# A change to a kernel

A Trainium2 kernel in raw Bass. Each change is traced through the code before it is run; then its result is given, and at the end why.

## The inputs

From the reference program:

~~~python
kernel_name = 'mk_xattn_ffn_d1_seqx_r2_a729a8'
~~~

The reference program's inputs, by name, type and shape:

~~~text
x: float32 [8, 1024, 512]
ctx_768: float32 [8, 64, 384]
L0_xattn_Wq: float32 [512, 512]
L0_xattn_bq: float32 [512]
L0_xattn_Wk: float32 [384, 512]
L0_xattn_bk: float32 [512]
L0_xattn_Wv: float32 [384, 512]
L0_xattn_bv: float32 [512]
L0_xattn_Wo: float32 [512, 512]
L0_xattn_bo: float32 [512]
L0_ffn_W1: float32 [512, 2048]
L0_ffn_b1: float32 [2048]
L0_ffn_quantum_phases: float32 [2048]
L0_ffn_quantum_weights_real: float32 [2048]
L0_ffn_quantum_weights_imag: float32 [2048]
L0_ffn_W2: float32 [2048, 512]
L0_ffn_b2: float32 [512]
~~~

## The kernel

This version passes the check below. Parts that the changes do not touch are left out, as marked.

~~~python
from contextlib import ExitStack
import math
import numpy as np
import concourse.bass as bass
from concourse import mybir
F32 = mybir.dt.float32
F32R = mybir.dt.float32r
I32 = mybir.dt.int32
ALU = mybir.AluOpType
ACT = mybir.ActivationFunctionType
AX_X = mybir.AxisListType.X
P = 128
BANKS, BANK = 8, 512
B, N, C = 8, 1024, 512
HEADS, KEYS, CK = 16, 64, 384
FF = 2048
D = C // HEADS
SCALE = float(D) ** -0.5
CLAMP = 10000.0
EPS = 1e-5
TOK = 512
TILES = B * N // TOK
TPB = N // TOK
NB = TOK // P
KC = C // P
KK = CK // P
HG = P // D
GROUPS = TILES * KC
GB = TPB * KC
SG = HG * KEYS
PAIRS = HG // 2
# ... lines 32 to 40 left out
LAG_B = 3
SCORE_BUFS = 3
STAGE = 2
ACTS = LAG_B + 1
XBUFS = 2
O_BUFS = 7
# ... lines 47 to 53 stand in the diff
        self.engine, self.seen = engine, {}
    def __call__(self, sem, value):
        if value > self.seen.get(id(sem), 0):
            self.engine.wait_ge(sem, value)
            self.seen[id(sem)] = value
# ... lines 59 to 61 left out
def plan_phase_a():
# ... lines 63 to 65 left out
    for i in range(STEPS_A):
        late = i - LAG_A
        if i < GROUPS:
            order.append(("s", i))
        if 0 <= late < GROUPS:
            order += [("pt", late * PAIRS + j) for j in range(PAIRS)]
        if i + 1 < GROUPS:
            order.append(("q", i + 1))
            if i % KC == KC - 2 and i + 2 < GROUPS:
# ... lines 75 to 79 left out
        if 0 <= late < GROUPS:
            order.append(("o", late))
        if i == GROUPS:
# ... lines 83 to 101 left out
def xattn_ffn(nc, x, ctx_768, wq, bq, wk, bk, wv, bv, wo, bo, w1, b1, phases, w_real, w_imag, w2, b2,
              out, x1_dram, v_dram, u_dram):
    x_rows = x.rearrange("b (t n p) c -> (b t) p n c", n=NB, p=P)
    x1_rows = x1_dram.rearrange("(t n p) c -> t p n c", n=NB, p=P)
    out_rows = out.rearrange("b (t n p) c -> (b t) p n c", n=NB, p=P)
    stack = ExitStack()
    with stack:
        def sem(name):
            return stack.enter_context(nc.semaphore(name))
        def sems(name, n):
            return [sem(f"{name}{i}") for i in range(n)]
        def sbuf(where, name, shape, dt=F32):
            return where.enter_context(nc.sbuf_tensor(name, shape, dt))
        ident = sbuf(stack, "ident", [P, P])
        ones = sbuf(stack, "ones", [P, 1])
        stage = sbuf(stack, "stage", [P, STAGE, C])
        bo_row = sbuf(stack, "bo_row", [P, C])
        shift_rows = sbuf(stack, "shift_rows", [P, 2, NB])
        x_sb = [sbuf(stack, f"x_sb{i}", [P, NB, C]) for i in range(XBUFS)]
        xt_hi = sbuf(stack, "xt_hi", [P, KC, TOK], F32R)
# ... lines 122 to 130 stand in the diff
        red = sbuf(stack, "red", [P, 8, FC])
        u_shift = sbuf(stack, "u_shift", [P, FC])
        gain = sbuf(stack, "gain", [P, FC])
        squares = sbuf(stack, "squares", [P, 2 * GROUPS])
        not_nan = sbuf(stack, "not_nan", [P, 2 * GROUPS])
        row_ok = sbuf(stack, "row_ok", [P, 1])
        ok_count = sbuf(stack, "ok_count", [1, 1], I32)
        start = ExitStack()
        wk_sb = sbuf(start, "wk_sb", [P, KK, C])
        wv_sb = sbuf(start, "wv_sb", [P, KK, C])
        ctxt = sbuf(start, "ctxt", [P, KK, B * KEYS])
        bv_row = sbuf(start, "bv_row", [P, C])
        first = ExitStack()
        ctx_sb = sbuf(first, "ctx_sb", [P, B // 2, CK])
        first.close()
        v_sb = sbuf(start, "v_sb", [P, B // 2, C])
        start.close()
        assert 2 * KK * C + KK * B * KEYS + C + (B // 2) * C <= 2 * HALF1 * C
        w1a_hi = sbuf(stack, "w1a_hi", [P, HALF1, KC, P], F32R)
        w1a_lo = sbuf(stack, "w1a_lo", [P, HALF1, KC, P], F32R)
        pa = ExitStack()
        wq_hi = sbuf(pa, "wq_hi", [P, KC, C], F32R)
        wq_lo = sbuf(pa, "wq_lo", [P, KC, C], F32R)
        kt = sbuf(pa, "kt", [P, KC, B * KEYS])
        k_masked = sbuf(pa, "k_masked", [P, HG, KEYS])
        kbd_hi = sbuf(pa, "kbd_hi", [P, KC, SG], F32R)
        kbd_lo = sbuf(pa, "kbd_lo", [P, KC, SG], F32R)
# ... lines 158 to 166 stand in the diff
        vbd_hi = sbuf(pa, "vbd_hi", [P, KC, PAIRS, P], F32R)
        vbd_lo = sbuf(pa, "vbd_lo", [P, KC, PAIRS, P], F32R)
        mask_v = sbuf(pa, "mask_v", [P, PAIRS, P])
        prob = sbuf(pa, "prob", [P, SCORE_BUFS, NB * HG, KEYS])
        halves = sbuf(pa, "halves", [P, NB * HG, KEYS // 2])
        top = sbuf(pa, "top", [P, 2, NB * HG])
        total = sbuf(pa, "total", [P, 2, NB * HG])
        inv = sbuf(pa, "inv", [P, 2, NB * HG])
        pt_hi = sbuf(pa, "pt_hi", [P, PAIRS, TOK], F32R)
        pt_lo = sbuf(pa, "pt_lo", [P, PAIRS, TOK], F32R)
        o_hi = sbuf(pa, "o_hi", [P, O_BUFS, TOK], F32R)
        o_lo = sbuf(pa, "o_lo", [P, O_BUFS, TOK], F32R)
        wo_hi = sbuf(pa, "wo_hi", [P, KC, C], F32R)
        wo_lo = sbuf(pa, "wo_lo", [P, KC, C], F32R)
        res = sbuf(pa, "res", [P, NB, C])
        u_sb = sbuf(pa, "u_sb", [B, C])
        vm_hi, vm_lo = (o[:, O_BUFS - 1, :].rearrange("p (k r b) -> p k r b", k=KC, b=B) for o in (o_hi, o_lo))
        pa.close()
        pb = ExitStack()
        turns = sbuf(pb, "turns", [P, 2, TOK])
        frac = sbuf(pb, "frac", [P, 2, TOK])
        hid = sbuf(pb, "hid", [P, 2, TOK])
        act_hi = sbuf(pb, "act_hi", [P, ACTS, TOK], F32R)
# ... lines 190 to 196 stand in the diff
        w2_lo = sbuf(pb, "w2_lo", [P, FC, C], F32R)
        pb.close()
        psum = stack.enter_context(nc.psum_tensor("psum", [P, BANKS, BANK], F32))
        order_a, order_b = plan_phase_a(), plan_phase_b()
        S_BANKS = NB * SG // BANK
        RING_A, RING_B = list(range(S_BANKS, BANKS)), list(range(NB))
        KT0_BANK = BANKS - 1
        Y_BANK = NB
        bank_of, before, held = {}, {}, {}
# ... lines 206 to 210 left out
        held.update({n: ("s", GROUPS - 1) for n in range(S_BANKS)})
# ... lines 212 to 215 left out
        const_ready = sem("const_ready")
        bq_in = sem("bq_in")
        ctx_in, kw_in, vw_in, bias_in, par_in, b2_in = (sem(n) for n in (
            "ctx_in", "kw_in", "vw_in", "bias_in", "par_in", "b2_in"))
        ctxt_psum, ctxt_done = sem("ctxt_psum"), sem("ctxt_done")
        kt_psum, kt_done = sem("kt_psum"), sem("kt_done")
        vn_psum, vn_done, vn_stored = sem("vn_psum"), sem("vn_done"), sem("vn_stored")
        bq_scaled = sem("bq_scaled")
        vm_psum, vm_done, vm_hi_done, vm_lo_done = (sem(n) for n in ("vm_psum", "vm_done", "vm_hi_done", "vm_lo_done"))
        u_psum, u_done, u_stored = sem("u_psum"), sem("u_done"), sem("u_stored")
        par_step, par_sin, par_done = sem("par_step"), sem("par_sin"), sem("par_done")
        x_in = sems("x_in", XBUFS)
        res_in = sems("res_in", NB)
        x1_stored = sems("x1_stored", NB)
        out_stored = sems("out_stored", XBUFS)
        wqo_in = sems("wqo_in", 2 * KC)
# ... lines 232 to 238 stand in the diff
        x_biased, x1_whole = sem("x_biased"), sem("x1_whole")
        xt_psum, xt_hi_done, xt_lo_done = sem("xt_psum"), sem("xt_hi_done"), sem("xt_lo_done")
        q_psum, q_hi_done, q_lo_done = sem("q_psum"), sem("q_hi_done"), sem("q_lo_done")
        k_masked_done, kbd_hi_done, kbd_lo_done = sem("k_masked_done"), sem("kbd_hi_done"), sem("kbd_lo_done")
        v_masked_done, vbd_hi_done, vbd_lo_done = sem("v_masked_done"), sem("vbd_hi_done"), sem("vbd_lo_done")
        s_psum, clip_done, square_done = sem("s_psum"), sem("clip_done"), sem("square_done")
        top_done, shift_done, exp_done = sem("top_done"), sem("shift_done"), sem("exp_done")
        total_done, inv_done, prob_done = sem("total_done"), sem("inv_done"), sem("prob_done")
# ... lines 247 to 253 stand in the diff
        wave_done, act_hi_done, act_lo_done = sem("wave_done"), sem("act_hi_done"), sem("act_lo_done")
        f_psum, y2_done = sem("f_psum"), sem("y2_done")
        freed_by = {"xt": xt_lo_done, "q": q_full_done, "pt": pt_lo_done, "o": o_lo_done, "y": y_done, "h": hid_done,
                    "v": vn_done, "k": kt_done, "m": vm_done, "u": u_done, "s": square_done}
        ups = {"s": S_BANKS}
        chunks = [(wq[k * P:(k + 1) * P, :], wq_hi[:, k, :], wq_lo[:, k, :], SCALE) for k in range(KC)]
        chunks += [(wo[k * P:(k + 1) * P, :], wo_hi[:, k, :], wo_lo[:, k, :], 1.0) for k in range(KC)]
        UNSTAGED = len(chunks)
        raw_q = prob[:].rearrange("p s h k -> p (s h k)")
        chunks += [(w1[f], w1a_hi[:, f], w1a_lo[:, f], 1.0) for f in range(HALF1)]
        CHUNKS_A = len(chunks)
        w2_chunk, w1_chunk = {}, {f: 2 * KC + f for f in range(HALF1)}
        for f in range(FC):
            w2_chunk[f] = len(chunks)
            chunks.append((w2[f * P:(f + 1) * P, :], w2_hi[:, f, :], w2_lo[:, f, :], 1.0))
            if f < FC - HALF1:
                w1_chunk[HALF1 + f] = len(chunks)
                chunks.append((w1[HALF1 + f], w1b_hi[:, f], w1b_lo[:, f], 1.0))
        def staged(c):
            if c < KC:
                return raw_q[:, c * C:(c + 1) * C], wqo_in[c], 16
# ... lines 275 to 277 left out
            return stage[:, n % STAGE, :], stage_in[n % STAGE], 16 * (n // STAGE + 1)
        def like(flat, ap):
            return flat.rearrange("p (k m) -> p k m", m=P) if len(ap.shape) == 3 else flat
        def split_hi(act, need, c):
            raw, loaded, value = staged(c)
            _, hi, _, scale = chunks[c]
            need(loaded, value)
            act.activation(hi, like(raw, hi), ACT.Copy, scale=scale).then_inc(w_hi_done, 1)
        def split_lo(dve, need, c):
            raw, loaded, value = staged(c)
            _, hi, lo, scale = chunks[c]
            need(loaded, value)
            need(w_hi_done, c + 1)
            dve.scalar_tensor_tensor(out=lo, in0=like(raw, lo), scalar=scale, in1=hi.bitcast(F32), op0=ALU.mult,
                                     op1=ALU.subtract).then_inc(w_lo_done, 1)
        def x_tile(T):
            return x_sb[T % XBUFS], x_in[T % XBUFS], 16 * (T // XBUFS + 1)
        def normalised(T):
            return x_sb[T % XBUFS] if T < TILES else xn
        def load_values(queue, need, b):
            need(vn_stored, 16 * (b // 2 + 1))
            if b >= 2:
                need(v_masked_done, KC * (b - 1))
# ... lines 301 to 316 stand in the diff
            return (b, at) if at < KC and 0 < b < B else None
        def next_values(i):
            b, at = divmod(i if i >= GB else i - 1, GB)
            return (b, at) if at < KC and 0 <= b < B else None
        def blocks_of(part):
            return range(part * NB // 2, (part + 1) * NB // 2)
        def residual(dve, need, t):
            tile = x_sb[t % XBUFS]
            need(x_biased, NB * (t + 1))
            need(f_psum, FC * (t + 1))
            for n in range(NB):
                dve.tensor_tensor(tile[:, n, :], psum[:, Y_BANK + n, :], tile[:, n, :], ALU.add).then_inc(y2_done, 1)
        block = stack.enter_context(nc.Block())
        @block.sync
        def _(sp):
            need = Waits(sp)
            def load_x(t):
                if t >= XBUFS:
                    need(xt_psum, KC * (t - XBUFS + 1))
                sp.dma_start(x_sb[t % XBUFS][:], x_rows[t]).then_inc(x_in[t % XBUFS], 16)
            def load_chunk(c):
                raw, loaded, _ = staged(c)
                if c >= UNSTAGED + STAGE:
                    need(w_lo_done, c - STAGE + 1)
                sp.dma_start(like(raw, chunks[c][1]), chunks[c][0]).then_inc(loaded, 16)
            def load_res(n):
                t, blk = divmod(n, NB)
                if n >= NB:
                    need(x1_stored[blk], 16 * (n // NB))
                else:
                    need(w_lo_done, UNSTAGED)
                sp.dma_start(res[:, blk, :], x_rows[t][:, blk, :]).then_inc(res_in[blk], 16)
            load_x(0)
            sp.dma_start(ctx_sb[:], ctx_768.rearrange("(n b) k c -> (b k) n c", b=2)).then_inc(ctx_in, 16)
            sp.dma_start(wk_sb[:], wk.rearrange("(k p) c -> p k c", p=P)).then_inc(kw_in, 16)
            for c in range(KC):
                load_chunk(c)
            sp.dma_start(wv_sb[:], wv.rearrange("(k p) c -> p k c", p=P)).then_inc(vw_in, 16)
# ... lines 355 to 357 left out
            def store_values(n):
                need(vn_done, n + 1)
                sp.dma_start(v_dram[2 * n:2 * n + 2].rearrange("b k c -> (b k) c"), v_sb[:, n, :])\
                    .then_inc(vn_stored, 16)
            store_values(0)
            for b in range(2):
                load_values(sp, need, b)
            for c in range(UNSTAGED, UNSTAGED + STAGE):
# ... lines 366 to 368 left out
            for n in range(1, B // 2):
# ... lines 370 to 373 left out
            sp.dma_start(u_dram, u_sb[:]).then_inc(u_stored, 16)
            for n in range(TILES * NB):
                t, blk = divmod(n, NB)
                need(y_done, n + 1)
                sp.dma_start(x1_rows[t][:, blk, :], res[:, blk, :]).then_inc(x1_stored[blk], 16)
                if 0 < n < TILES * NB - NB + 1:
                    load_res(n + NB - 1)
                if blk == 1 and t + 4 < TILES:
                    load_x(t + 4)
                if blk == 2 and t % TPB == 0 and t // TPB + 2 < B:
# ... lines 384 to 389 stand in the diff
                load_chunk(c)
            for t in range(TILES):
                slot = t % XBUFS
                need(y2_done, NB * (t + 1))
# ... lines 394 to 399 stand in the diff
            need(u_stored, 16)
        @block.gpsimd
        def _(pool):
            need = Waits(pool)
            made = 0
            def const(instruction):
                nonlocal made
                made += 1
# ... lines 408 to 414 stand in the diff
            const(pool.memset(pick[:], 1.0 / KEYS))
            const(pool.affine_select(out=ident[:], in_=ident[:], compare_op=ALU.not_equal, fill=1.0, base=0,
                                     pattern=[[-1, P]], channel_multiplier=1))
            const(pool.affine_select(out=mask_k[:], in_=mask_k[:], compare_op=ALU.is_ge, fill=0.0, base=0,
                                     pattern=[[-D, HG]], channel_multiplier=1))
            for half in range(2):
                rows = slice(half * KEYS, (half + 1) * KEYS)
                const(pool.affine_select(out=mask_v[rows], in_=mask_v[rows], compare_op=ALU.is_ge, fill=0.0,
                                         base=-D * half, pattern=[[-2 * D, PAIRS], [1, P]], channel_multiplier=0))
                const(pool.memset(pick[rows, 1 - half:2 - half], 0.0))
            const(pool.affine_select(out=mask_k[:], in_=mask_k[:], compare_op=ALU.is_ge, fill=0.0, base=D - 1,
                                     pattern=[[D, HG]], channel_multiplier=-1))
            for half in range(2):
                rows = slice(half * KEYS, (half + 1) * KEYS)
                const(pool.affine_select(out=mask_v[rows], in_=mask_v[rows], compare_op=ALU.is_ge, fill=0.0,
                                         base=D * half + D - 1, pattern=[[2 * D, PAIRS], [-1, P]],
# ... lines 431 to 450 stand in the diff
                need(bias_in, 48)
                pool.tensor_tensor(tile[:, n, :], tile[:, n, :], bo_row[:], ALU.add).then_inc(x1_whole, 1)
            def add_last_bias(t, n):
                tile, loaded, value = x_tile(TILES + t)
                need(xn_done, TILES + t + 1)
                need(x1_whole, NB * t + n + 1)
                need(b2_in, 16)
                pool.tensor_tensor(tile[:, n, :], tile[:, n, :], b2_row[:], ALU.add).then_inc(x_biased, 1)
            def mask_keys(b, g):
# ... lines 460 to 466 left out
                pool.tensor_tensor(k_masked[:], kt[:, g, b * KEYS:(b + 1) * KEYS].unsqueeze(1).to_broadcast([P, HG, KEYS]),
                                   mask_k[:].unsqueeze(2).to_broadcast([P, HG, KEYS]), ALU.mult)\
                    .then_inc(k_masked_done, 1)
            def mask_values(b, g):
# ... lines 471 to 474 left out
                pool.tensor_tensor(v_masked[:], v_in[:, b % 2, g * P:(g + 1) * P].unsqueeze(1).to_broadcast([P, PAIRS, P]),
                                   mask_v[:], ALU.mult).then_inc(v_masked_done, 1)
            def q_to_lo(i):
                need(q_hi_done, i + 1)
                pool.tensor_tensor(q_lo[:, i % 2, :], q_full[:], q_hi[:, i % 2, :].bitcast(F32), ALU.subtract)\
                    .then_inc(q_lo_done, 1)
            def add_halves(i):
# ... lines 482 to 484 left out
                rows = prob[:, i % SCORE_BUFS]
                pool.tensor_tensor(halves[:], rows[:, :, 0:KEYS // 2], rows[:, :, KEYS // 2:KEYS], ALU.add)\
                    .then_inc(halves_done, 1)
            def shift(i):
                need(top_done, i + 1)
                rows = prob[:, i % SCORE_BUFS]
                pool.tensor_tensor(rows, rows, top[:, i % 2, :].unsqueeze(2).to_broadcast([P, NB * HG, KEYS]),
                                   ALU.subtract).then_inc(shift_done, 1)
            def normalise(i):
                need(inv_done, i + 1)
                rows = prob[:, i % SCORE_BUFS]
                pool.tensor_tensor(rows, rows, inv[:, i % 2, :].unsqueeze(2).to_broadcast([P, NB * HG, KEYS]),
                                   ALU.mult).then_inc(prob_done, 1)
            rsqrt(0)
            mask_keys(0, 0)
            q_to_lo(0)
            for i in range(GROUPS + 1):
# ... lines 502 to 507 stand in the diff
                    mask_keys(*next_keys(i - 1))
                if next_values(i - 1):
                    mask_values(*next_values(i - 1))
                if i:
                    normalise(i - 1)
                if i < GROUPS:
# ... lines 514 to 544 stand in the diff
                for f in range(FC):
                    j = t * FC + f
                    need(whole_done, j + 1)
                    pool.tensor_tensor(frac[:, j % 2, :], turns[:, j % 2, :], frac[:, j % 2, :], ALU.subtract)\
                        .then_inc(frac_done, 1)
                    if t + 1 < TILES:
                        if f in (LN_AT, LN_AT + 1):
                            for n in blocks_of(f - LN_AT):
                                add_output_bias(t + 1, n)
                        if f == LN_AT + 3:
                            rsqrt(TILES + t + 1)
                        if f in (LN_AT + 6, LN_AT + 7):
                            for n in blocks_of(f - LN_AT - 6):
                                add_last_bias(t + 1, n)
        @block.scalar
        def _(act):
# ... lines 561 to 563 left out
            for dst, src in ((bv_row, bv), (bo_row, bo)):
                act.dma_start(dst[:], src.partition_broadcast(P)).then_inc(bias_in, 16)
# ... lines 566 to 571 left out
            def xt_to_hi(n):
                T, k = divmod(n, KC)
                need(xt_psum, n + 1)
                if 0 < T < TILES:
                    need(q_psum, KC * T)
                elif T == TILES:
                    need(q_psum, GROUPS)
                elif T > TILES:
                    need(h_psum, FC * (T - TILES))
                act.activation(xt_hi[:, k, :], bank(("xt", n)), ACT.Copy).then_inc(xt_hi_done, 1)
            def layer_rows(T, blocks):
                tile, loaded, value = x_tile(T)
# ... lines 584 to 590 stand in the diff
                    last = act.activation(normalised(T)[:, n, :], tile[:, n, :], ACT.Identity, bias=shift_rows[:, T % 2, n:n + 1],
                                          scale=rstd[:, T % 2, n:n + 1])
                last.then_inc(xn_done if NB - 1 in blocks else xn_half, 1)
            def q_to_hi(i):
# ... lines 595 to 598 left out
                act.activation(q_full[:], bank(("q", i)), ACT.Identity, bias=bq_sb[:, i % KC:i % KC + 1])\
                    .then_inc(q_full_done, 1)
                if i >= 2:
                    need(s_psum, S_BANKS * (i - 1))
                need(q_full_done, i + 1)
                act.activation(q_hi[:, i % 2, :], q_full[:], ACT.Copy).then_inc(q_hi_done, 1)
            def keys_to_hi(b, g):
                need(k_masked_done, b * KC + g + 1)
                if b:
                    need(s_psum, S_BANKS * ((b - 1) * GB + GB - KC + g + 1))
# ... lines 609 to 617 left out
            layer_rows(0, range(NB))
            need(bias_in, 48)
            need(kt0_psum, KC)
            for g in range(KC):
                act.activation(kt[:, g, 0:KEYS], psum[:, KT0_BANK, g * KEYS:(g + 1) * KEYS], ACT.Identity,
# ... lines 623 to 625 left out
                split_hi(act, need, k)
            keys_to_hi(0, 0)
            q_to_hi(0)
# ... lines 629 to 635 stand in the diff
                        need(clip_done, n + 1)
                        scores = psum[:, n % S_BANKS, :]
                        act.activation(scores, scores, ACT.Square, accum_out=squares[:, n:n + 1])\
                            .then_inc(square_done, 1)
                if late >= 0:
                    for n in range(late * PAIRS, (late + 1) * PAIRS):
# ... lines 642 to 647 stand in the diff
                    keys_to_hi(*next_keys(i - 1))
                if next_values(i - 1):
                    values_to_hi(*next_values(i - 1))
                if i + 1 < GROUPS:
                    q_to_hi(i + 1)
                if i < GROUPS:
                    need(shift_done, i + 1)
                    rows = prob[:, i % SCORE_BUFS]
                    act.activation(rows, rows, ACT.Exp).then_inc(exp_done, 1)
                for k in (range(2) if i == 0 else range(i + 1, i + 2) if i < KC - 1 else ()):
                    need(kt_psum, k + 1)
                    act.activation(kt[:, k, KEYS:], bank(("k", k))[:, KEYS:], ACT.Identity, bias=bk_sb[:, k:k + 1])\
# ... lines 660 to 665 left out
                if i == M_STEP + 1:
                    need(vm_done, 1)
                    act.activation(vm_hi, v_mean[:].unsqueeze(2).to_broadcast([P, KC, P // B, B]), ACT.Copy)\
                        .then_inc(vm_hi_done, 1)
                if g == KC - 1 and 1 <= t <= HALF1:
                    need(vm_psum, 1)
                    need(vn_stored, 16 * (B // 2))
                    split_hi(act, need, UNSTAGED + t - 1)
                if late >= 0:
                    need(o_psum, late + 1)
                    if late == O_BUFS - 1:
                        need(u_psum, 1)
                    if late >= O_BUFS:
# ... lines 679 to 691 stand in the diff
            def finish(j):
                need(frac_done, j + 1)
                act.activation(frac[:, j % 2, :], frac[:, j % 2, :], ACT.Sin, scale=SIN_SCALE).then_inc(sin_done, 1)
                need(wave_done, j + 1)
                if j >= ACTS:
                    need(f_psum, j - ACTS + 1)
                act.activation(act_hi[:, j % ACTS, :], hid[:, j % 2, :], ACT.Relu).then_inc(act_hi_done, 1)
            need(s_psum, S_BANKS * GROUPS)
            for j in range(TILES * FC):
                t, f = divmod(j, FC)
# ... lines 702 to 714 left out
                if t + 1 < TILES and f in (LN_AT + 4, LN_AT + 5):
                    layer_rows(TILES + t + 1, blocks_of(f - LN_AT - 4))
# ... lines 717 to 722 left out
        def _(dve):
# ... lines 724 to 736 left out
            def layer_stats(T, blocks):
                tile, loaded, value = x_tile(T)
                need(loaded, value)
                if T >= 2:
                    need(shift_rows_done, T - 1)
                for n in blocks:
                    if T >= TILES:
                        need(x1_whole, NB * (T - TILES) + n + 1)
                    dve.bn_stats(stats[:, T % 2, n, :], tile[:, n, :]).then_inc(stats_raw, 1)
                if NB - 1 in blocks:
                    need(stats_raw, NB * (T + 1))
# ... lines 748 to 753 stand in the diff
                dve.tensor_tensor(xt_lo[:, k, :], bank(("xt", n)), xt_hi[:, k, :].bitcast(F32), ALU.subtract)\
                    .then_inc(xt_lo_done, 1)
            theta, w_re, w_im, bias1 = (par[:, n, :] for n in range(4))
            def phases_reduced():
                need(par_in, 64)
                def reduce_phase(dst, src, tmp):
                    par_scalar(tmp, src, 1.0 / TWO_PI, ROUND, ALU.mult, ALU.add)
                    par_scalar(tmp, tmp, ROUND, None, ALU.subtract)
                    par_tensor(dst, tmp, -PI_A, src, ALU.mult, ALU.add)
                    par_tensor(dst, tmp, -PI_B, dst, ALU.mult, ALU.add)
                    par_tensor(dst, tmp, -PI_C, dst, ALU.mult, ALU.add)
                reduce_phase(red[:, 1, :], theta, red[:, 0, :])
                par_scalar(red[:, 2, :], red[:, 1, :], math.pi / 2, None, ALU.add)
# ... lines 767 to 770 left out
                assert steps == PAR_REDUCED
                par_tensor(red[:, 2, :], bias1, 0.1, red[:, 1, :], ALU.mult, ALU.add)
                par_scalar(u_shift[:], red[:, 2, :], 1.0 / TWO_PI, None, ALU.mult)
            def phases_gain():
                need(par_sin, 1)
                par_tensor(red[:, 0, :], red[:, 6, :], 1.0, w_re, ALU.mult, ALU.mult)
                par_tensor(red[:, 2, :], red[:, 5, :], 1.0, w_im, ALU.mult, ALU.mult)
# ... lines 778 to 783 stand in the diff
            def keys_to_lo(b, g):
                need(kbd_hi_done, b * KC + g + 1)
# ... lines 786 to 791 left out
            def values_rows(n):
                need(vn_psum, n + 1)
                need(bias_in, 48)
                dve.tensor_tensor(v_sb[:, n, :], bank(("v", n)), bv_row[:], ALU.add).then_inc(vn_done, 1)
            def x1_block(n):
                blk = n % NB
                need(res_in[blk], 16 * (n // NB + 1))
                need(y_psum, n + 1)
                dve.tensor_tensor(res[:, blk, :], bank(("y", n)), res[:, blk, :], ALU.add).then_inc(y_done, 1)
# ... lines 801 to 809 left out
            for i in range(STEPS_A):
                t, g = divmod(i, KC)
                late = i - LAG_A
                if 1 <= late <= GROUPS:
                    o_to_lo(late - 1)
                if 1 <= i <= GROUPS:
# ... lines 816 to 818 left out
                    dve.reduce_sum(total[:, (i - 1) % 2, :], halves[:], AX_X).then_inc(total_done, 1)
                    need(total_done, i)
                    dve.reciprocal(inv[:, (i - 1) % 2, :], total[:, (i - 1) % 2, :]).then_inc(inv_done, 1)
                if i == GROUPS:
                    need(square_done, S_BANKS * GROUPS)
                    dve.tensor_tensor(not_nan[:], squares[:], squares[:], ALU.is_equal).then_inc(nan_step, 1)
                    need(nan_step, 1)
                    dve.tensor_reduce(row_ok[:], not_nan[:], AX_X, ALU.min).then_inc(nan_step, 1)
                if i < GROUPS:
                    if i >= SCORE_BUFS:
                        need(pt_psum, PAIRS * (i - SCORE_BUFS + 1))
                    for n in range(S_BANKS * i, S_BANKS * (i + 1)):
                        need(s_psum, n + 1)
                        half = n % S_BANKS
                        rows = NB * HG // S_BANKS
                        dve.tensor_scalar(prob[:, i % SCORE_BUFS, half * rows:(half + 1) * rows, :]
                                          .rearrange("p h k -> p (h k)"), psum[:, half, :], CLAMP, -CLAMP,
                                          ALU.min, ALU.max).then_inc(clip_done, 1)
                    need(clip_done, S_BANKS * (i + 1))
# ... lines 838 to 843 stand in the diff
                        dve.tensor_tensor(pt_lo[:, n % PAIRS, :], bank(("pt", n)), pt_hi[:, n % PAIRS, :].bitcast(F32),
                                          ALU.subtract).then_inc(pt_lo_done, 1)
# ... lines 846 to 851 left out
                for T, n in layer_norm_slot(i):
                    layer_stats(T, range(n, n + 1))
# ... lines 854 to 856 left out
                if 1 <= i < B // 2:
# ... lines 858 to 860 left out
                if i == M_STEP:
                    need(vm_psum, 1)
                    dve.tensor_copy(v_mean[:], bank(("m", 0))[:, 0:KC * B].rearrange("p (k b) -> p k b", b=B))\
                        .then_inc(vm_done, 1)
                if i == M_STEP + 1:
                    need(vm_hi_done, 1)
                    need(vm_done, 1)
                    dve.tensor_tensor(vm_lo, v_mean[:].unsqueeze(2).to_broadcast([P, KC, P // B, B]),
                                      vm_hi.bitcast(F32), ALU.subtract).then_inc(vm_lo_done, 1)
                if i == U_STEP:
                    need(u_psum, 1)
                    dve.tensor_copy(u_sb[:], bank(("u", 0))[0:B, :]).then_inc(u_done, 1)
                if g == KC - 1 and 1 <= t <= HALF1:
                    need(vm_psum, 1)
                    need(vn_stored, 16 * (B // 2))
                    split_lo(dve, need, UNSTAGED + t - 1)
                if i == 3 * KC + 1:
                    phases_reduced()
# ... lines 879 to 888 stand in the diff
                need(sin_done, j + 1)
                need(hid_done, j + 1)
                f = j % FC
                dve.scalar_tensor_tensor(out=hid[:, j % 2, :], in0=frac[:, j % 2, :], scalar=gain[:, f:f + 1],
                                         in1=hid[:, j % 2, :], op0=ALU.mult, op1=ALU.add).then_inc(wave_done, 1)
                need(act_hi_done, j + 1)
# ... lines 895 to 900 stand in the diff
                if f == LAG_B - 1 and t > 0:
                    residual(dve, need, t - 1)
# ... lines 903 to 905 left out
                dve.tensor_scalar(frac[:, j % 2, :], turns[:, j % 2, :], ROUND, ROUND, ALU.add, ALU.subtract)\
# ... lines 907 to 913 left out
                    phase_a_over(need)
                for c in later_chunks(j):
# ... lines 916 to 921 stand in the diff
        def _(pe):
            need = Waits(pe)
            def product(o, stationary, moving, first=True, last=True):
                (a_hi, a_lo), (b_hi, b_lo) = stationary, moving
                for n, (a, b_) in enumerate(((a_hi, b_hi), (a_hi, b_lo), (a_lo, b_hi))):
                    m = pe.matmul(o, a, b_, start=first and n == 0, stop=last and n == 2)
# ... lines 928 to 932 left out
            need(const_ready, CONSTS)
            need(ctx_in, 16)
            for k in range(KK):
                for n in range(B // 2):
# ... lines 937 to 939 left out
            def kt0(_):
                need(kw_in, 16)
                for g in range(KC):
                    for k in range(KK):
                        m = pe.matmul(psum[:, KT0_BANK, g * KEYS:(g + 1) * KEYS], wk_sb[:, k, g * P:(g + 1) * P],
                                      ctxt[:, k, 0:KEYS], start=k == 0, stop=k == KK - 1)
                    m.then_inc(kt0_psum, 1)
            def k_(g):
                bank_free(("k", g))
                for k in range(KK):
                    m = pe.matmul(bank(("k", g))[:, KEYS:], wk_sb[:, k, g * P:(g + 1) * P], ctxt[:, k, KEYS:],
# ... lines 951 to 961 left out
            def m_(_):
                need(vn_done, B // 2)
                bank_free(("m", 0))
                for n in range(B // 2):
                    for g in range(KC):
                        m = pe.matmul(bank(("m", 0))[:, g * B + 2 * n:g * B + 2 * n + 2], v_sb[:, n, g * P:(g + 1) * P],
                                      pick[:], start=True, stop=True)
                m.then_inc(vm_psum, 1)
            def u(_):
# ... lines 971 to 977 left out
            def nan(_):
                need(nan_step, 2)
                pe.matmul(psum[0:1, 0, 0:1], row_ok[:], ones[:], start=True, stop=True).then_inc(nan_psum, 1)
            def xt(n):
                T, k = divmod(n, KC)
                need(xn_done, T + 1)
                bank_free(("xt", n))
                for blk in range(NB):
                    m = pe.transpose(bank(("xt", n))[:, blk * P:(blk + 1) * P], normalised(T)[:, blk, k * P:(k + 1) * P],
                                     ident[:])
                m.then_inc(xt_psum, 1)
            def q(i):
                t, g = divmod(i, KC)
# ... lines 991 to 998 left out
            def s(i):
                t, g = divmod(i, KC)
                need(q_lo_done, i + 1)
                need(kbd_lo_done, (t // TPB) * KC + g + 1)
                per_bank = BANK // SG
                for blk in range(NB):
                    half, at = divmod(blk, per_bank)
                    if i:
                        need(square_done, S_BANKS * (i - 1) + half + 1)
                    toks = slice(blk * P, (blk + 1) * P)
                    m = product(psum[:, half, at * SG:(at + 1) * SG], (q_hi[:, i % 2, toks], q_lo[:, i % 2, toks]),
                                (kbd_hi[:, g, :], kbd_lo[:, g, :]))
                    if at == per_bank - 1:
                        m.then_inc(s_psum, 1)
            def pt(n):
                i, j = divmod(n, PAIRS)
                need(prob_done, i + 1)
                bank_free(("pt", n))
                for blk in range(NB):
# ... lines 1018 to 1030 left out
            def y(n):
                t, blk = divmod(n, NB)
# ... lines 1033 to 1040 left out
                m.then_inc(y_psum, 1)
# ... lines 1042 to 1070 left out
def kernel(x, ctx_768, L0_xattn_Wq, L0_xattn_bq, L0_xattn_Wk, L0_xattn_bk, L0_xattn_Wv, L0_xattn_bv, L0_xattn_Wo,
# ... lines 1072 to 1092 left out
    x1_dram = nc.dram_tensor("x1_dram", (B * N, C), F32, kind="Internal").ap()
    v_dram = nc.dram_tensor("v_dram", (B, KEYS, C), F32, kind="Internal").ap()
    u_dram = nc.dram_tensor("u_dram", (B, C), F32, kind="Internal").ap()
# ... lines 1096 to 1098 left out
~~~

## The check

Each version is built for the chip and then run in the instruction-level simulator with its race detector on. The run must end, and the outputs must be finite and agree with the reference within bounds. A version can fail by a data race, a semaphore race, a deadlock, NaN or inf, wrong values, a read of memory that it has not written, or a refusal by the build. The simulator fills memory that was never written with NaN and refuses most reads of bytes that still belong to an earlier tile.

## Change 1, to the kernel above

~~~diff
--- before.py
+++ after.py
@@ -47,7 +47,8 @@
 M_STEP, U_STEP = 4, 6
 STEPS_A = GROUPS + LAG_A + NB
 LN_AT = 7
-CONSTS = 15
+GUARDED = TILES - 2
+CONSTS = 14
 PAR_REDUCED = 13
 class Waits:
     def __init__(self, engine):
@@ -122,9 +123,7 @@
         xt_lo = sbuf(stack, "xt_lo", [P, KC, TOK], F32R)
         stats = sbuf(stack, "stats", [P, 2, NB, 6])
         mv = sbuf(stack, "mv", [P, 2, NB, 2])
-        var_eps = sbuf(stack, "var_eps", [P, 2, NB])
         rstd = sbuf(stack, "rstd", [P, 2, NB])
-        minus_half = sbuf(stack, "minus_half", [P, NB])
         bq_sb = sbuf(stack, "bq_sb", [P, KC])
         bk_sb = sbuf(stack, "bk_sb", [P, KC])
         par = sbuf(stack, "par", [P, 4, FC])
@@ -158,9 +157,9 @@
         v_mean = sbuf(pa, "v_mean", [P, KC, B])
         pick = sbuf(pa, "pick", [P, 2])
         mask_k = sbuf(pa, "mask_k", [P, HG])
-        EARLY = 2 * KC * C + KC * B * KEYS + HG * KEYS + 2 * KC * SG
         q_hi = sbuf(pa, "q_hi", [P, 2, TOK], F32R)
         q_lo = sbuf(pa, "q_lo", [P, 2, TOK], F32R)
+        EARLY = 2 * KC * C + KC * B * KEYS + HG * KEYS + 2 * KC * SG + 2 * 2 * TOK
         q_full = sbuf(pa, "q_full", [P, TOK])
         v_in = sbuf(pa, "v_in", [P, 2, C])
         v_masked = sbuf(pa, "v_masked", [P, PAIRS, P])
@@ -190,7 +189,7 @@
         act_lo = sbuf(pb, "act_lo", [P, ACTS, TOK], F32R)
         b2_row = sbuf(pb, "b2_row", [P, C])
         xn = sbuf(pb, "xn", [P, NB, C])
-        assert (3 * 2 + 2 * ACTS) * TOK + C <= EARLY
+        assert (3 * 2 + 2 * ACTS) * TOK + C + NB * C <= EARLY
         w1b_hi = sbuf(pb, "w1b_hi", [P, FC - HALF1, KC, P], F32R)
         w1b_lo = sbuf(pb, "w1b_lo", [P, FC - HALF1, KC, P], F32R)
         w2_hi = sbuf(pb, "w2_hi", [P, FC, C], F32R)
@@ -232,7 +231,7 @@
         stage_in = sems("stage_in", STAGE)
         w_hi_done, w_lo_done = sem("w_hi_done"), sem("w_lo_done")
         v_dma = sems("v_dma", 2)
-        stats_done, eps_done, rstd_done, xn_done = (sem(n) for n in ("stats_done", "eps_done", "rstd_done", "xn_done"))
+        stats_done, rstd_done, xn_done = sem("stats_done"), sem("rstd_done"), sem("xn_done")
         stats_raw, shift_rows_done, xn_half = sem("stats_raw"), sem("shift_rows_done"), sem("xn_half")
         q_full_done, halves_done, kt0_done = sem("q_full_done"), sem("halves_done"), sem("kt0_done")
         kt0_psum = sem("kt0_psum")
@@ -247,7 +246,8 @@
         pt_psum, pt_hi_done, pt_lo_done = sem("pt_psum"), sem("pt_hi_done"), sem("pt_lo_done")
         o_psum, o_hi_done, o_lo_done = sem("o_psum"), sem("o_hi_done"), sem("o_lo_done")
         y_psum, y_done = sem("y_psum"), sem("y_done")
-        nan_step, nan_psum, nan_count, guard_done = (sem(n) for n in ("nan_step", "nan_psum", "nan_count", "guard_done"))
+        nan_step, nan_psum, nan_count = (sem(n) for n in ("nan_step", "nan_psum", "nan_count"))
+        guard_done, last_done = sem("guard_done"), sem("last_done")
         fix_in, fix_add, fix_out = sem("fix_in"), sem("fix_add"), sem("fix_out")
         h_psum, turns_done, hid_done = sem("h_psum"), sem("turns_done"), sem("hid_done")
         whole_done, frac_done, sin_done = sem("whole_done"), sem("frac_done"), sem("sin_done")
@@ -301,16 +301,16 @@
             for half in range(2):
                 queue.dma_start(v_in[half * KEYS:(half + 1) * KEYS, b % 2, :], v_dram[b]).then_inc(v_dma[b % 2], 16)
         def later_chunks(j):
-            first = CHUNKS_A + (2 + 2 * j if j else 0)
-            return range(min(first, len(chunks)), min(CHUNKS_A + 4 + 2 * j, len(chunks)))
+            return range(min(CHUNKS_A + STAGE * j, len(chunks)), min(CHUNKS_A + STAGE * (j + 1), len(chunks)))
         def phase_a_over(need):
             for blk in range(NB):
                 need(x1_stored[blk], 16 * TILES)
             need(u_stored, 16)
+            need(last_done, 1)
         def layer_norm_slot(i):
             if i == 0:
                 return [(1, n) for n in range(NB)]
-            T, n = divmod(i + 2 * KC - 1, KC)
+            T, n = divmod(i + 2 * KC, KC)
             return [(T, n)] if 1 < T < TILES else []
         def next_keys(i):
             b, at = divmod(i + KC, GB)
@@ -384,6 +384,12 @@
                     load_values(sp, need, t // TPB + 2)
                 if blk == NB - 1 and UNSTAGED + STAGE + t < CHUNKS_A + STAGE:
                     load_chunk(UNSTAGED + STAGE + t)
+                if n == NB * GUARDED + 1:
+                    need(guard_done, 1)
+                    need(xt_psum, KC * TILES)
+                    for T in range(TILES, TILES + XBUFS):
+                        tile, loaded, _ = x_tile(T)
+                        sp.dma_start(tile[:], x1_rows[T - TILES]).then_inc(loaded, 16)
             need(s_psum, S_BANKS * GROUPS)
             sp.dma_start(b2_row[:], b2.partition_broadcast(P)).then_inc(b2_in, 16)
             for c in range(CHUNKS_A + STAGE, len(chunks)):
@@ -394,6 +400,8 @@
                 sp.dma_start(out_rows[t], x_sb[slot][:]).then_inc(out_stored[slot], 16)
                 if t + XBUFS < TILES:
                     need(out_stored[slot], 16 * (t // XBUFS + 1))
+                    if t + XBUFS >= GUARDED:
+                        need(last_done, 1)
                     sp.dma_start(x_sb[slot][:], x1_rows[t + XBUFS]).then_inc(x_in[slot], 16)
             for slot in range(XBUFS):
                 need(out_stored[slot], 16 * (TILES // XBUFS))
@@ -408,7 +416,6 @@
                 instruction.then_inc(const_ready, 1)
                 need(const_ready, made)
             const(pool.memset(ident[:], 0.0))
-            const(pool.memset(minus_half[:], -0.5))
             const(pool.memset(mask_k[:], 1.0))
             const(pool.memset(mask_v[:], 1.0))
             const(pool.memset(ones[:], 1.0))
@@ -431,20 +438,11 @@
                                          channel_multiplier=0))
             assert made == CONSTS
             def rsqrt(T):
-                s = T % 2
                 need(stats_done, T + 1)
                 if T >= 2:
                     need(xn_done, T - 1)
-                need(const_ready, CONSTS)
-                pool.tensor_scalar(var_eps[:, s, :], mv[:, s, :, 1], EPS, 1.0, ALU.add, ALU.mult)\
-                    .then_inc(eps_done, 1)
-                pool.tensor_scalar(shift_rows[:, s, :], mv[:, s, :, 0], -1.0, 1.0, ALU.mult, ALU.mult)\
-                    .then_inc(eps_done, 1)
-                need(eps_done, 2 * (T + 1))
-                pool.tensor_tensor(rstd[:, s, :], var_eps[:, s, :], minus_half[:], ALU.pow).then_inc(rstd_done, 1)
-                need(rstd_done, T + 1)
-                pool.tensor_tensor(shift_rows[:, s, :], shift_rows[:, s, :], rstd[:, s, :], ALU.mult)\
-                    .then_inc(shift_rows_done, 1)
+                pool.tensor_scalar(rstd[:, T % 2, :], mv[:, T % 2, :, 1], EPS, -0.5, ALU.add, ALU.pow)\
+                    .then_inc(rstd_done, 1)
             def add_output_bias(t, n):
                 tile, loaded, value = x_tile(TILES + t)
                 need(loaded, value)
@@ -502,6 +500,8 @@
                 t, g = divmod(i, KC)
                 if i:
                     add_halves(i - 1)
+                if i % KC == 0 and 1 < i // KC + 1 < TILES or i == 1:
+                    rsqrt(i // KC + 1)
                 if i + 1 < KC:
                     mask_keys(0, i + 1)
                 if next_keys(i - 1):
@@ -514,31 +514,40 @@
                     shift(i)
                 if i + 1 < GROUPS:
                     q_to_lo(i + 1)
-                if g == 0 and t + 1 < TILES:
-                    rsqrt(t + 1)
             need(nan_count, 1)
             count = pool.alloc_register("rows_without_nan")
             pool.reg_load(count, ok_count[0:1, 0:1])
+            def uniform(n, rows, tile, u_row, b):
+                if n:
+                    pool.wait_ge(fix_out, 16 * n)
+                pool.dma_start(tile, rows(x_rows)).then_inc(fix_in, 16)
+                pool.dma_start(u_row, u_dram[b].partition_broadcast(P)).then_inc(fix_in, 16)
+                pool.wait_ge(fix_in, 32 * (n + 1))
+                pool.tensor_tensor(tile, tile, u_row.unsqueeze(1).to_broadcast([P, tile.shape[1], C]), ALU.add)\
+                    .then_inc(fix_add, 1)
+                pool.wait_ge(fix_add, n + 1)
+                pool.dma_start(rows(x1_rows), tile).then_inc(fix_out, 16)
             with pool.If_ne(count, P):
                 pool.wait_ge(xt_psum, KC * TILES)
                 pool.wait_ge(u_stored, 16)
                 for blk in range(NB):
-                    pool.wait_ge(x1_stored[blk], 16 * TILES)
-                for t in range(TILES):
-                    if t:
-                        pool.wait_ge(fix_out, 16 * t)
-                    pool.dma_start(x_sb[0][:], x_rows[t]).then_inc(fix_in, 16)
-                    pool.dma_start(x_sb[1][:, 0, :], u_dram[t // TPB].partition_broadcast(P)).then_inc(fix_in, 16)
-                    pool.wait_ge(fix_in, 32 * (t + 1))
-                    pool.tensor_tensor(x_sb[0][:], x_sb[0][:], x_sb[1][:, 0:1, :].to_broadcast([P, NB, C]), ALU.add)\
-                        .then_inc(fix_add, 1)
-                    pool.wait_ge(fix_add, t + 1)
-                    pool.dma_start(x1_rows[t], x_sb[0][:]).then_inc(fix_out, 16)
-                pool.wait_ge(fix_out, 16 * TILES)
+                    pool.wait_ge(x1_stored[blk], 16 * GUARDED)
+                for t in range(GUARDED):
+                    uniform(t, lambda x: x[t], x_sb[0][:], x_sb[1][:, 0, :], t // TPB)
+                pool.wait_ge(fix_out, 16 * GUARDED)
             pool.memset(ones[:], 1.0).then_inc(guard_done, 1)
             for n in range(NB):
                 add_output_bias(0, n)
             rsqrt(TILES)
+            with pool.If_ne(count, P):
+                for blk in range(NB):
+                    pool.wait_ge(x1_stored[blk], 16 * TILES)
+                for m in range((TILES - GUARDED) * NB):
+                    t, blk = GUARDED + m // NB, m % NB
+                    uniform(GUARDED + m, lambda x: x[t][:, blk:blk + 1, :], q_full[:].unsqueeze(1),
+                            halves[:].rearrange("p h k -> p (h k)"), t // TPB)
+                pool.wait_ge(fix_out, 16 * (GUARDED + (TILES - GUARDED) * NB))
+            pool.memset(ones[:], 1.0).then_inc(last_done, 1)
             for n in range(NB):
                 add_last_bias(0, n)
             for t in range(TILES):
@@ -584,7 +593,7 @@
                 need(loaded, value)
                 need(shift_rows_done, T + 1)
                 if T == TILES:
-                    need(y_psum, NB * TILES)
+                    need(s_psum, S_BANKS * GROUPS)
                 if T > TILES:
                     need(xt_psum, KC * T)
                 for n in blocks:
@@ -629,7 +638,7 @@
             for i in range(GROUPS + LAG_A):
                 t, g = divmod(i, KC)
                 late = i - LAG_A
-                if g == 1 and t + 1 < TILES:
+                if g == 1 and 1 < t + 1 < TILES:
                     layer_rows(t + 1, range(NB))
                 if i < GROUPS:
                     for n in range(S_BANKS * i, S_BANKS * (i + 1)):
@@ -642,6 +651,8 @@
                         need(pt_psum, n + 1)
                         need(o_psum, late)
                         act.activation(pt_hi[:, n % PAIRS, :], bank(("pt", n)), ACT.Copy).then_inc(pt_hi_done, 1)
+                if i == 1:
+                    layer_rows(1, range(NB))
                 if i + 1 < KC:
                     keys_to_hi(0, i + 1)
                 if next_keys(i - 1):
@@ -679,13 +690,6 @@
                         need(y_psum, NB * ((late - O_BUFS) // KC + 1))
                     act.activation(o_hi[:, late % O_BUFS, :], bank(("o", late)), ACT.Copy).then_inc(o_hi_done, 1)
             param_sines()
-            need(guard_done, 1)
-            for T in range(TILES, TILES + XBUFS):
-                tile, loaded, _ = x_tile(T)
-                need(xt_psum, KC * TILES)
-                for blk in range(NB):
-                    need(x1_stored[blk], 16 * XBUFS)
-                act.dma_start(tile[:], x1_rows[T - TILES]).then_inc(loaded, 16)
             layer_rows(TILES, range(NB))
             for k in range(KC):
                 xt_to_hi(TILES * KC + k)
@@ -748,6 +752,11 @@
                     for n in range(NB):
                         last = dve.bn_aggr(mv[:, T % 2, n, :], stats[:, T % 2, n, :])
                     last.then_inc(stats_done, 1)
+            def layer_shift(T):
+                need(rstd_done, T + 1)
+                dve.scalar_tensor_tensor(out=shift_rows[:, T % 2, :], in0=mv[:, T % 2, :, 0], scalar=-1.0,
+                                         in1=rstd[:, T % 2, :], op0=ALU.mult, op1=ALU.mult)\
+                    .then_inc(shift_rows_done, 1)
             def xt_to_lo(n):
                 T, k = divmod(n, KC)
                 need(xt_hi_done, n + 1)
@@ -778,6 +787,7 @@
                 par_tensor(red[:, 0, :], red[:, 0, :], 1.0, red[:, 2, :], ALU.mult, ALU.add)
                 par_tensor(gain[:], red[:, 0, :], 0.1, w_im, ALU.mult, ALU.mult)
             layer_stats(0, range(NB))
+            layer_shift(0)
             for k in range(KK):
                 need(ctxt_psum, k + 1)
                 dve.tensor_copy(ctxt[:, k, :], psum[:, k, :]).then_inc(ctxt_done, 1)
@@ -838,6 +848,8 @@
                     if i >= 2:
                         need(shift_done, i - 1)
                     dve.reduce_max(top[:, i % 2, :], prob[:, i % SCORE_BUFS], AX_X).then_inc(top_done, 1)
+                if i % KC == 0 and 1 < i // KC + 1 < TILES or i == 1:
+                    layer_shift(i // KC + 1)
                 if 0 <= late < GROUPS:
                     for n in range(late * PAIRS, (late + 1) * PAIRS):
                         need(pt_hi_done, n + 1)
@@ -879,10 +891,12 @@
                 if i == GROUPS:
                     need(nan_psum, 1)
                     dve.tensor_copy(ok_count[:], psum[0:1, 0, 0:1]).then_inc(nan_count, 1)
+                if i in (STEPS_A - 3, STEPS_A - 2):
+                    layer_stats(TILES, blocks_of(i - STEPS_A + 3))
+                if i == STEPS_A - 1:
+                    layer_shift(TILES)
                 if output_block(i) is not None:
                     x1_block(output_block(i))
-            phases_gain()
-            layer_stats(TILES, range(NB))
             for k in range(KC):
                 xt_to_lo(TILES * KC + k)
             def finish(j):
@@ -895,6 +909,7 @@
                 dve.scalar_tensor_tensor(out=act_lo[:, j % ACTS, :], in0=hid[:, j % 2, :], scalar=0.0,
                                          in1=act_hi[:, j % ACTS, :].bitcast(F32), op0=ALU.max, op1=ALU.subtract)\
                     .then_inc(act_lo_done, 1)
+            phases_gain()
             need(s_psum, S_BANKS * GROUPS)
             for j in range(TILES * FC):
                 t, f = divmod(j, FC)
@@ -916,6 +931,8 @@
                     split_lo(dve, need, c)
                 if t + 1 < TILES and f in (LN_AT + 1, LN_AT + 2):
                     layer_stats(TILES + t + 1, blocks_of(f - LN_AT - 1))
+                if t + 1 < TILES and f == LN_AT + 3:
+                    layer_shift(TILES + t + 1)
             finish(TILES * FC - 1)
             residual(dve, need, TILES - 1)
         @block.tensor
~~~

### Trace

1. The hunks, in order.
   - `GUARDED = TILES - 2` = 14, and `CONSTS` goes 15 to 14.
   - `var_eps` and `minus_half` go.
   - `EARLY` moves past `q_hi`/`q_lo`, and its assert gains `NB * C`.
   - `eps_done` goes and `last_done` comes.
   - `later_chunks` is regrouped, and `phase_a_over` also waits for `last_done`.
   - `layer_norm_slot` loses a `- 1`.
   - SP takes over the x1 reloads for tiles 16 and 17 at block 57, and waits for `last_done` before later reloads.
   - Pool `rsqrt` becomes one instruction, called at new places, and the NaN guard is split in two.
   - ACT: `layer_rows(1)` moves, the `T == TILES` wait changes, and the reload DMAs go.
   - DVE: a new `layer_shift`, `layer_stats(TILES)` moves inside the phase A loop, and `phases_gain` moves.

2. Constants. Pool makes 5 memsets (`ident`, `mask_k`, `mask_v`, `ones`, `pick`), 2 selects, 2*2 in the first half loop, 1 select and 2 in the last loop: 14. `assert made == CONSTS` holds.

3. Space overlay. `EARLY` = 4096 + 2048 + 256 + 2048 + 2048 = 10496. The need is (6 + 8)*512 + 512 + 2048 = 9728. The assert holds. `xn` may now reach into q_hi/q_lo. Its first write is in ACT `layer_rows(TILES)`, which waits `need(s_psum, S_BANKS * GROUPS)`. The last scores product is the last reader of q_hi, q_lo and kbd, so that wait covers the PE reads.

4. Rsqrt chain. `pool.tensor_scalar(rstd..., mv[..., 1], EPS, -0.5, ALU.add, ALU.pow)` gives (var+eps)^-0.5. `layer_shift` writes -mean*rstd after `need(rstd_done, T + 1)`. May shift_rows[T%2] still be in use by ACT? Pool's rsqrt(T) waited `need(xn_done, T - 1)`, so tile T-2 is finished, and DVE inherits that through rstd_done. ACT waits for `shift_rows_done`, which implies rstd. This closes. T=0 is also served: `rsqrt(0)` and `layer_shift(0)` stand before the loops.

5. Call places. The condition `i % KC == 0 and 1 < i // KC + 1 < TILES or i == 1` gives T=1 at i=1 (1//4+1 = 1), T=2 at i=4, T=3 at i=8, up to T=15 at i=56. Pool and DVE use the same condition. Statistics for T=2 must therefore be complete by DVE step 3, which is why the slot function moved by one.

6. Slot function by hand. `if i == 0: return [(1, n) for n in range(NB)]` is unchanged. For the other steps, `T, n = divmod(i + 2 * KC, KC)`:
   - i=1: divmod(9,4) = (2,1).
   - i=2: (2,2).
   - i=3: (2,3).
   - i=4: (3,0), i=7: (3,3).
   - i=52: (15,0), i=55: (15,3), i=56: T=16, empty list.

   Where does (2,0) come? It belongs to i=0, since divmod(8,4) = (2,0), but the early return for i=0 yields only tile 1. In the old form i=1 gave divmod(8,4) = (2,0), so all four blocks came. Now block 0 of tile 2 is never visited.

7. Consequence in `layer_stats`. Each block does `dve.bn_stats(...).then_inc(stats_raw, 1)`, and with `NB - 1 in blocks` it does `need(stats_raw, NB * (T + 1))`. Count: tile 0 before the loop makes 4; i=0 tile 1 makes 8 and its wait for 8 passes; i=1 makes 9, i=2 makes 10, i=3 makes 11. At i=3 the blocks are range(3,4), so the wait is for 4*3 = 12. The value is 11. Every increment of stats_raw comes from this same function on this same engine, and later ones stand behind the wait. Could a hidden line supply (2,0)? The omitted lines are unchanged, and in the old schedule all four blocks of tile 2 already came from the slots, so an additional call would have been a duplicate. `Waits` emits the wait because 12 exceeds the seen 8.

8. Is anything before this stuck or racing? DVE step 1 `layer_shift(1)` needs rstd_done 2. Pool issues rsqrt(1) in its step 1 after `add_halves(0)`, which depends on step 0 work, and before `shift(1)`. stats_done 2 came at DVE i=0. ACT's `layer_rows(1)` at i=1 stands after the squares of step 1, which need clips that DVE issues before layer_shift(1). No cycle there. mv[0] for tile 2 would be written only after the failing wait.

9. Spread of the stall. DVE stops at step 3, so stats_done never reaches 3. Pool `rsqrt(2)` at i=4 waits for 3, ACT `layer_rows(2)` needs shift_rows_done 3, PE `xt` of tile 2 needs xn_done 3, and SP waits for vn_done. Nobody can raise stats_raw.

10. Remaining places. SP at n = 57 waits `guard_done`; `load_res(60)` is issued before it, and the guard's `x1_stored[blk]` 16*14 is met by blocks 0 to 55. x1 of tiles 0 and 1 is known stored to SP from the `load_res` waits. `xt_psum` 64 covers the x_sb reads before the reload. The Pool chain guard_done, output bias, `rsqrt(TILES)` precedes the second guard's wait for 16*16, so DVE's last x1 blocks do not wait on it. This part looks consistent. The exact `output_block` lines are left out.

11. `later_chunks`: j=0 gives 2 chunks, j=1 the next 2, contiguous with none skipped. The w2 chunk of f is split at j=f, ahead of its use `LAG_B` = 3 steps later. Closed. In the guards, `q_full` viewed as [P,1,512] and `halves` as 16*32 = 512 match C.

12. Weighing. One fault is found, and it holds on every schedule: DVE waits for stats_raw 12 when only 11 increments precede it. Nothing printed fails earlier. The forecast is that the simulator stops with all engines waiting, early in phase A, before any output is produced.

Verdict before the run: it deadlocks (chance of passing: 3 in 100).

### Result

The version was refused by the build.

~~~text
AssertionError: tensor_scalar on nc.gpsimd: op0=add and op1=pow must each be one of bypass, add, subtract, mult, max, min, is_equal, is_gt, is_ge, is_le, is_lt, the Pool engine's TENSOR_SCALAR op set (neuron-cc: NCC_IXCG966 "Instruction engine check failed (Pool)"; a bit-vector op pair is a Vector-engine-only form there, NCC_IBIR766). not_equal and the bit-vector ops run on nc.vector.tensor_scalar; divide, pow, mod and abs_max on neither engine's tensor_scalar
  line 1113, in kernel: xattn_ffn(nc, *args, out, x1_dram, v_dram, u_dram)
  line 409, in xattn_ffn: @block.gpsimd
  line 496, in _: rsqrt(0)
  line 444, in rsqrt: pool.tensor_scalar(rstd[:, T % 2, :], mv[:, T % 2, :, 1], EPS, -0.5, ALU.add, ALU.pow)\
~~~

## Trying a fix

The message says that `op0=add and op1=pow` is outside the op set of the Pool engine's `tensor_scalar`, and that `pow` is on neither engine's `tensor_scalar`. The first call, `rsqrt(0)`, reaches the fused instruction that the change wrote in place of a `tensor_scalar` followed by a `tensor_tensor` with `ALU.pow`. A repair can add EPS with a legal pair and take the power through Pool's `tensor_tensor`, as the passing kernel did. That needs `minus_half`, its memset, `CONSTS` of 15 and `eps_done`, now one increment per tile. The sum can stand in `rstd`, so `var_eps` stays away. Separately, steps 6 and 7 found that block 0 of tile 2 is never visited, leaving `stats_raw` at 11 of 12. Step 1 gets it back, because the old schedule placed it there.

~~~diff
--- before.py
+++ after.py
@@ -49,5 +49,5 @@
 LN_AT = 7
 GUARDED = TILES - 2
-CONSTS = 14
+CONSTS = 15
 PAR_REDUCED = 13
 class Waits:
@@ -125,4 +125,5 @@
         mv = sbuf(stack, "mv", [P, 2, NB, 2])
         rstd = sbuf(stack, "rstd", [P, 2, NB])
+        minus_half = sbuf(stack, "minus_half", [P, NB])
         bq_sb = sbuf(stack, "bq_sb", [P, KC])
         bk_sb = sbuf(stack, "bk_sb", [P, KC])
@@ -232,5 +233,5 @@
         w_hi_done, w_lo_done = sem("w_hi_done"), sem("w_lo_done")
         v_dma = sems("v_dma", 2)
-        stats_done, rstd_done, xn_done = sem("stats_done"), sem("rstd_done"), sem("xn_done")
+        stats_done, eps_done, rstd_done, xn_done = (sem(n) for n in ("stats_done", "eps_done", "rstd_done", "xn_done"))
         stats_raw, shift_rows_done, xn_half = sem("stats_raw"), sem("shift_rows_done"), sem("xn_half")
         q_full_done, halves_done, kt0_done = sem("q_full_done"), sem("halves_done"), sem("kt0_done")
@@ -311,4 +312,6 @@
             if i == 0:
                 return [(1, n) for n in range(NB)]
+            if i == 1:
+                return [(2, 0), (2, 1)]
             T, n = divmod(i + 2 * KC, KC)
             return [(T, n)] if 1 < T < TILES else []
@@ -417,4 +420,5 @@
                 need(const_ready, made)
             const(pool.memset(ident[:], 0.0))
+            const(pool.memset(minus_half[:], -0.5))
             const(pool.memset(mask_k[:], 1.0))
             const(pool.memset(mask_v[:], 1.0))
@@ -442,6 +446,8 @@
                 if T >= 2:
                     need(xn_done, T - 1)
-                pool.tensor_scalar(rstd[:, T % 2, :], mv[:, T % 2, :, 1], EPS, -0.5, ALU.add, ALU.pow)\
-                    .then_inc(rstd_done, 1)
+                pool.tensor_scalar(rstd[:, T % 2, :], mv[:, T % 2, :, 1], EPS, 1.0, ALU.add, ALU.mult)\
+                    .then_inc(eps_done, 1)
+                need(eps_done, T + 1)
+                pool.tensor_tensor(rstd[:, T % 2, :], rstd[:, T % 2, :], minus_half[:], ALU.pow).then_inc(rstd_done, 1)
             def add_output_bias(t, n):
                 tile, loaded, value = x_tile(TILES + t)
~~~

Both Pool instructions use forms that the passing kernel built, `eps_done` orders the in-place power, and `xn_done` still protects the reused `rstd` slot. The constants come to 15. Step 1 gives tile 2 two blocks, so `stats_raw` reaches 12 at step 3. The remaining risk is that statistics of later tiles run one step earlier than before, against loads that depend on left-out `LAG_A` and `output_block` lines, and on the moved reloads. A pass is more likely than not. Chance of passing: 66 in 100.

The patched version passed the check.

The pass confirms that the patched version builds and runs clean; it was not run on a chip. The patch cures the refusal and, in the same try, the missing block of tile 2, though no run tested the two hunks apart, so the predicted stall was never seen. It gives up the single-instruction `rsqrt`; `var_eps` stays out and the shift stays on DVE. The printed code shows no other place to mend.

## Why change 1 failed

The rule comes from the message: each op of a Pool `tensor_scalar` must be in that instruction's op set. It is applied while the kernel is built, so no loop trip, semaphore or race is examined in this version.

Before the change, Pool's `tensor_scalar` lines in `rsqrt` used only `ALU.add` and `ALU.mult`. The power came from `pool.tensor_tensor(rstd[:, s, :], var_eps[:, s, :], minus_half[:], ALU.pow)`, which the build accepts.

On a chip. The build refuses this version, so no program exists and nothing reaches a chip.

The trace in hindsight. Step 4 went wrong. It stated that the fused `tensor_scalar` "gives (var+eps)^-0.5" and tested only ordering. The removed lines gave a warning: an add paired with a multiply by 1.0, then `pow` only in `tensor_tensor` against a whole `minus_half` tile. That detour called for a check of the op set. Step 12's "Nothing printed fails earlier" is therefore false, and so is its forecast of a stop in the simulator. Step 11's "The w2 chunk of f is split at j=f" holds only up to f = FC - HALF1. Past that the list holds no w1 chunks between the w2 chunks, so DVE splits them at an earlier j, which does no harm to their use.

Steps 6 and 7 recount correctly by the printed lines, but the build stops first, so no run showed that deadlock. The patched version does not have it, because `return [(2, 0), (2, 1)]` at i=1 supplies the missing block.

To carry over. When a change fuses several instructions into one, check each ALU op against the set allowed for that instruction form on that engine before tracing order. `pow` in Pool's `tensor_tensor` does not show that `tensor_scalar` accepts it.
